# A change to a kernel

A Trainium2 kernel in raw Bass for eight cores. Each change is traced through the code before it is run; then its result is given, and at the end why.

## The inputs

From the reference program:

~~~python
kernel_name = 'mk_prb_d1_jaxref_1024_72dfa4'
~~~

The reference program's inputs, by name, type and shape, before any split over the cores:

~~~text
L0_attn_x: float32 [4, 4096, 1024]
L0_attn_qkv_w: float32 [1024, 3072]
L0_attn_qkv_b: float32 [3072]
L0_attn_rq_w: float32 [1024, 256]
L0_attn_rq_b: float32 [256]
L0_attn_rkv_w: float32 [1024, 512]
L0_attn_rkv_b: float32 [512]
L0_attn_rout_w: float32 [256, 1024]
L0_attn_rout_b: float32 [1024]
L0_attn_out_w: float32 [1024, 1024]
L0_attn_out_b: float32 [1024]
L0_attn_gl_w: float32 [64, 1]
L0_attn_gr_w: float32 [64, 1]
L0_ffn_w_gate: float32 [4096, 1024]
L0_ffn_w_up: float32 [4096, 1024]
L0_ffn_w_down: float32 [1024, 4096]
~~~

## The kernel

This version passes the check below. Parts that the changes do not touch are left out, as marked.

~~~python
import numpy as np
import ml_dtypes
from contextlib import ExitStack
import concourse.bass as bass
import concourse.mybir as mybir
from concourse.bass_utils import run_bass_kernel_spmd
from concourse.alu_op_type import AluOpType as Alu
F32 = mybir.dt.float32
BF16 = mybir.dt.bfloat16
F16 = mybir.dt.float16
I16 = mybir.dt.int16
FP8 = mybir.dt.float8e4
AFT = mybir.ActivationFunctionType
AX = mybir.AxisListType
D = 1024
S = 4096
B = 4
NH = 16
HD = 64
WIN = 128
LD = 256
LH = 4
NLAT = 64
INNER = 4096
T = 2048
NT = 16
NEG = -1.0e9
C_H = 12609024.0
H_OFF = 1536.0
EPS = 1e-5
ARENA0 = 23552
ARENA_CAP = 229376
NXB = 9
def build_nc():
    nc = bass.Bass("TRN2", target_bir_lowering=False)
    def din(name, shape, dt=F32):
        return nc.dram_tensor(name, list(shape), dt, kind="ExternalInput").ap()
# ... lines 38 to 53 left out
    outb_in = din("outb_in", [128, D])
    glgr_in = din("glgr_in", [128, 2, HD])
    identb_in = din("identb_in", [128, 128], BF16)
    identh_in = din("identh_in", [128, 128], F16)
# ... lines 58 to 61 left out
    y = nc.dram_tensor("y", [T, D], F32, kind="ExternalOutput").ap()
    xq_scr = nc.dram_tensor("xq_scr", [NT, 128, D], BF16, kind="Internal").ap()
    attn_scr = nc.dram_tensor("attn_scr", [NT, 128, D], F32, kind="Internal").ap()
    def nbytes(shape, dt):
        size = 1 if dt == FP8 else 2 if dt in (BF16, F16) else 4
        return int(np.prod(shape[1:])) * size
    def AT(name, shape, dt, off):
        assert off % 32 == 0, (name, off)
        assert off + nbytes(shape, dt) <= ARENA_CAP - ARENA0, name
        t = nc.alloc_sbuf_tensor_at(name, list(shape), dt, offset=ARENA0 + off)
        return t.ap()
    cursor = [0]
    def NEXT(name, shape, dt):
        off = cursor[0]
        cursor[0] = (off + nbytes(shape, dt) + 31) // 32 * 32
        return AT(name, shape, dt, off)
    identb = NEXT("identb", [128, 128], BF16)
    identh = NEXT("identh", [128, 128], F16)
    sxr = NEXT("sxr", [128, NT], F32)
    gsc = NEXT("gsc", [128, NT], F32)
    usc = NEXT("usc", [128, NT], F32)
    wsc = NEXT("wsc", [128, 8], F32)
    absS = NEXT("absS", [128, 96], F32)
    stt = NEXT("stt", [128, 4], F32)
    wrow = NEXT("wrow", [128, 4], F32)
    onesf = NEXT("onesf", [128, 130], F32)
    am = NEXT("am", [128, 1], F32)
    t1 = NEXT("t1", [128, 1], F32)
    t3 = NEXT("t3", [128, 1], F32)
    hmax = NEXT("hmax", [128, 128], F32)
    sh_t = NEXT("sh_t", [128, 4], F32)
    dsc_t = NEXT("dsc_t", [128, 4], F32)
    F0 = cursor[0]
    lmask_t = NEXT("lmask_t", [128, 3, 128], BF16)
    latmask_t = NEXT("latmask_t", [128, 16, 64], BF16)
    bins = NEXT("bins", [128, 2], F32)
    qkb = NEXT("qkb", [128, 16], F32)
    rqb = NEXT("rqb", [128, 2], F32)
    rkvb = NEXT("rkvb", [128, 4], F32)
    vb = NEXT("vb", [128, D], F32)
    routb = NEXT("routb", [128, D], F32)
    glgr = NEXT("glgr", [128, 2, HD], F32)
    bvg = NEXT("bvg", [128, NH], F32)
    rbg = NEXT("rbg", [128, NH], F32)
    XN = NEXT("XN", [128, 17, 8, 128], BF16)
    Wqkv = NEXT("Wqkv", [128, 8, 3 * D], BF16)
    Wrq = NEXT("Wrq", [128, 8, LD], BF16)
    Wvg = NEXT("Wvg", [128, 8, NH], BF16)
    Wout = NEXT("Wout", [128, 8, D], BF16)
    RVO = NEXT("RVO", [128, 2, D], BF16)
    RVOg = NEXT("RVOg", [128, 2, NH], BF16)
    ROLL0 = cursor[0]
    q_fm = NEXT("q_fm", [128, 2, 8, 128], BF16)
    rq_fm = NEXT("rq_fm", [128, 2, 128], BF16)
    rkz = NEXT("rkz", [128, 2, 2, 64], BF16)
    k_fm = NEXT("k_fm", [128, 3, 8, 128], BF16)
    vext = NEXT("vext", [128, 3, NH, 66], BF16)
    P = NEXT("P", [128, 2, 4, 256], BF16)
    PT = NEXT("PT", [128, 2, 8, 128], BF16)
    lsf = NEXT("lsf", [128, 4, 64], F32)
    lpb = NEXT("lpb", [128, 256], BF16)
    lpT = NEXT("lpT", [128, 2, 128], BF16)
    slabA = NEXT("slabA", [128, 4, 1024], F32)
    ROLL1 = cursor[0]
    AVs = NEXT("AVs", [128, NH, 66], F32)
    rem = NEXT("rem", [128, D], F32)
    m1 = NEXT("m1", [128, D], BF16)
    m2 = NEXT("m2", [128, D], BF16)
    mixT = NEXT("mixT", [128, 8, 128], BF16)
    OB0 = cursor[0]
    obuf = NEXT("obuf", [128, 2, D], F32)
    XR0 = cursor[0]
    xres = NEXT("xres", [128, 2, D], F32)
    smax = NEXT("smax", [128, 2, 4], F32)
    lm = NEXT("lm", [128, 4], F32)
    lr = NEXT("lr", [128, 4], F32)
    rs = NEXT("rs", [128, NH], F32)
    zt = NEXT("zt", [128, NH], F32)
    et = NEXT("et", [128, NH], F32)
    ga = NEXT("ga", [128, NH], F32)
    gb = NEXT("gb", [128, NH], F32)
    rgl = NEXT("rgl", [128, NH], F32)
    bst = NEXT("bst", [128, 5, 2, 6], F32)
    mvv = NEXT("mvv", [128, 2, 5, 2], F32)
    ve = NEXT("ve", [128, 2, 5], F32)
    sd = NEXT("sd", [128, 2, 5], F32)
    r0 = NEXT("r0", [128, 5], F32)
    tt = NEXT("tt", [128, 5], F32)
    rr = NEXT("rr", [128, 2, 5], F32)
    nm = NEXT("nm", [128, 2, 5], F32)
    amx = NEXT("amx", [128, 5], F32)
    amn = NEXT("amn", [128, 5], F32)
    sq = NEXT("sq", [128, 2, 5], F32)
    xb = AT("xb", [128, NXB, D], F32, ROLL0)
    xnb = AT("xnb", [128, 3, D], BF16, ROLL0 + 4096 * NXB)
    assert ROLL0 + 4096 * NXB + 6144 <= ROLL1
    xqt = AT("xqt", [128, 4, D], BF16, XR0)
    wtmp = AT("wtmp", [128, NH, HD], F32, ROLL1)
    rkvw = AT("rkvw", [128, 8, 2 * LD], BF16, OB0)
    CX0 = OB0 - 3 * 2048 - 4096
    Wrout = AT("Wrout", [128, 2, D], BF16, CX0)
    pooled = AT("pooled", [128, D], BF16, CX0 + 4096)
    pooledT = AT("pooledT", [128, 8, 64], BF16, CX0 + 6144)
    rvz = AT("rvz", [128, 2, 2, 64], BF16, CX0 + 8192)
    poolz = AT("poolz", [128, 196], BF16, CX0 + 8192 + 512)
    WG = AT("WG", [128, 8, INNER], FP8, F0)
    WU = AT("WU", [128, 8, INNER], FP8, F0 + 32768)
    WD = AT("WD", [128, 32, D], FP8, F0 + 65536)
    H = AT("H", [128, 3, INNER], F32, F0 + 98304)
    XQ = AT("XQ", [128, 4, 8, 128], BF16, F0 + 147456)
    slab = AT("slab", [128, 4, 2048], F32, F0 + 155648)
    xh = AT("xh", [128, 2, 32, 128], BF16, F0 + 155648)
    atl = AT("atl", [128, 2, D], F32, F0 + 172032)
    yb = AT("yb", [128, 2, D], F32, F0 + 180224)
    sg_sb = AT("sg_sb", [128, 2, 512], F32, F0 + 188416)
    outb = AT("outb", [128, D], F32, F0 + 192512)
    psum = nc.alloc_psum_tensor("psum", [128, 4096], F32).ap()
    pb = [psum[:, 512 * i:512 * i + 512] for i in range(8)]
    pd = psum[:, 2048:3072]
    es = ExitStack()
    def sem(name):
        return es.enter_context(nc.semaphore(name))
    def sem2(name):
        return [sem(name + "0"), sem(name + "1")]
    pe_done = sem("pe_done")
    act_done = sem("act_done")
    dve_done = sem("dve_done")
    pool_done = sem("pool_done")
    def stage_start(e, n):
        e.wait_ge(pe_done, n)
        e.wait_ge(act_done, n)
        e.wait_ge(dve_done, n)
        e.wait_ge(pool_done, n)
    def stage_end(e, own):
        e.drain().then_inc(own, 1)
    x_in = [sem("x_in%d" % i) for i in range(NXB)]
    const_in = sem("const_in")
    ident_in = sem("ident_in")
    ln_step = sem("ln_step")
    ve_ready = sem("ve_ready")
    mean_ready = sem("mean_ready")
    sd_ready = sem("sd_ready")
    rr_ready = sem("rr_ready")
    z_ready = sem("z_ready")
    sq_ready = sem("sq_ready")
    xn_ready = sem("xn_ready")
    xr_ready = sem("xr_ready")
    xn_used = sem("xn_used")
    xt_mm = sem("xt_mm")
    xqt_mm = sem("xqt_mm")
    x_evac = sem("x_evac")
    xq_evac = sem("xq_evac")
    xq_out = [sem("xq_out%d" % i) for i in range(4)]
    ones_ready = sem("ones_ready")
    wv_in = sem("wv_in")
    wq_in = sem("wq_in")
    gd_step = sem("gd_step")
    GROUPS = [list(range(0, 5))] + [list(range(a, a + 4))
                                    for a in range(5, 33, 4)]
    NG = len(GROUPS)
    def x_src(j):
        if j == 0:
            return x_halo[:, :]
        if j <= NT:
            return x_own[128 * (j - 1):128 * j, :]
        return x_other[128 * (j - 17):128 * (j - 16), :]
    def is_own(j):
        return 1 <= j <= NT
    def sp_ln(e):
        e.dma_start(out=identb[:, :], in_=identb_in[:, :]).then_inc(ident_in, 16)
        e.dma_start(out=identh[:, :], in_=identh_in[:, :]).then_inc(ident_in, 16)
        e.dma_start(out=poolz[:, :], in_=poolz_in[:, :]).then_inc(ident_in, 16)
        for j in range(33):
# ... lines 235 to 246 left out
            if j == 8:
                for dst, src in [
                    (lmask_t[:, :, :], lmask[:, :, :]),
                    (latmask_t[:, :, :], latmask[:, :, :]),
# ... lines 251 to 254 left out
                ]:
                    e.dma_start(out=dst, in_=src).then_inc(const_in, 16)
    def dve_ln(e):
        n = 0
# ... lines 259 to 261 left out
        for g, js in enumerate(GROUPS):
# ... lines 263 to 278 left out
            e.tensor_scalar(out=ve[:, b, 0:m], in0=mvv[:, b, 0:m, 1],
                            scalar1=EPS, scalar2=None,
                            op0=Alu.add).then_inc(ve_ready, 1)
            for k in own:
                e.tensor_scalar(out=xb[:, js[k] % NXB, :],
# ... lines 284 to 298 left out
            e.tensor_scalar(out=tt[:, 0:m], in0=tt[:, 0:m], scalar1=-0.5,
                            scalar2=1.5, op0=Alu.mult,
                            op1=Alu.add).then_inc(ln_step, 1)
            n += 1
            e.wait_ge(ln_step, n)
# ... lines 304 to 312 left out
            if own:
                lo, hi = own[0], own[-1] + 1
                t0 = js[lo] - 1
                for k in range(lo, hi):
                    e.wait_ge(z_ready, js[k])
                    inst = e.reduce_max(amx[:, k:k + 1],
                                        xb[:, js[k] % NXB, :], axis=AX.X,
                                        apply_absolute_value=True)
                inst.then_inc(ln_step, 1)
                n += 1
# ... lines 323 to 345 left out
        def x_copy(j):
            e.wait_ge(xt_mm, j + 1)
            e.copy(XN[:, j, :, :].rearrange("p a n -> p (a n)"),
                   pb[j % 4].bitcast(BF16)).then_inc(x_evac, 1)
        def xq_copy(i):
            e.wait_ge(xqt_mm, i + 1)
            if i >= 4:
                e.wait_ge(xq_out[i % 4], 16 * (i // 4))
            e.activation(out=xqt[:, i % 4, :], in_=pb[6 + i % 2].bitcast(F16),
                         func=AFT.Copy, bias=-H_OFF).then_inc(xq_evac, 1)
# ... lines 356 to 391 left out
    def pe_ln(e):
        e.wait_ge(ident_in, 48)
        for g, js in enumerate(GROUPS):
            for j in js:
                e.wait_ge(xn_ready, j + 1)
                if j <= NT:
# ... lines 398 to 400 left out
                    for c in range(8):
                        sl = slice(128 * c, 128 * c + 128)
                        inst = e.transpose(bank[:, sl], xnb[:, j % 3, sl],
                                           identb[:, :])
                    inst.then_inc(xt_mm, 1)
                if j == 0:
# ... lines 407 to 428 left out
    def pool_ln(e):
# ... lines 430 to 445 left out
        for r in range(10):
            if r < 8:
                row, dst = Wqkv[:, r, 2048:3072], Wvg[:, r, :]
            else:
                row, dst = (vb, routb)[r - 8][:, :], (bvg, rbg)[r - 8][:, :]
            if n:
                e.wait_ge(gd_step, n)
            e.tensor_tensor(
                out=wtmp[:, :, :],
                in0=row.rearrange("p (h d) -> p h d", h=NH),
                in1=glgr[:, 1 if r == 9 else 0, :].unsqueeze(1).broadcast_to(
                    [128, NH, HD]), op=Alu.mult).then_inc(gd_step, 1)
            n += 1
            for w in (32, 16, 8, 4, 2, 1):
                e.wait_ge(gd_step, n)
                out = wtmp[:, :, 0:w] if w > 1 else dst.unsqueeze(2)
                e.tensor_tensor(out=out, in0=wtmp[:, :, 0:w],
                                in1=wtmp[:, :, w:2 * w],
                                op=Alu.add).then_inc(gd_step, 1)
                n += 1
        e.wait_ge(wq_in, 16 * 6)
# ... lines 467 to 508 left out
    e_gate = sem("e_gate")
    m1_done = sem("m1_done")
    m2_done = sem("m2_done")
    mt_mm = sem("mt_mm")
    mt_evac = sem("mt_evac")
    o_mm = sem("o_mm")
    o_evac = sem("o_evac")
    o_out = sem2("o_out")
    def s_view(p):
        return psum[:, 1024 * p:1024 * p + 1024].rearrange(
            "p (b h j) -> p h b j", b=2, h=4)
# ... lines 520 to 535 left out
    def pe_attn(e):
        def qk_chunk(bank, col, half, j):
            for oc in range(4):
                c0 = col + 512 * half + 128 * oc
                for kk in range(8):
                    inst = e.matmul(bank[:, 128 * oc:128 * oc + 128],
                                    Wqkv[:, kk, c0:c0 + 128], XN[:, j, kk, :],
                                    start=(kk == 0), stop=(kk == 7))
            return inst
        def v_chunk(bank, half, j):
            c0 = 2048 + 512 * half
            for kk in range(8):
                inst = e.matmul(bank[:, :], XN[:, j, kk, :],
                                Wqkv[:, kk, c0:c0 + 512],
                                start=(kk == 0), stop=(kk == 7))
            return inst
        def vgate_chunk(bank, j):
            for kk in range(8):
                inst = e.matmul(bank[:, 256:272], XN[:, j, kk, :],
                                Wvg[:, kk, :], start=(kk == 0),
                                stop=(kk == 7))
            return inst
        def rq_chunk(bank, j):
            for oc in range(2):
                for kk in range(8):
                    inst = e.matmul(bank[:, 128 * oc:128 * oc + 128],
                                    Wrq[:, kk, 128 * oc:128 * oc + 128],
                                    XN[:, j, kk, :], start=(kk == 0),
                                    stop=(kk == 7))
            return inst
        def scores(t, hh):
            for p in range(2):
                e.matmul(pb[2 * p][:, :], identb[:, :],
                         lmask_t[:, 0, :].unsqueeze(1).broadcast_to(
                             [128, 4, 128]), start=True, stop=False)
                e.matmul(pb[2 * p + 1][:, :], identb[:, :],
                         lmask_t[:, 2 if t == 0 else 1, :].unsqueeze(
                             1).broadcast_to([128, 4, 128]),
                         start=True, stop=False)
            for i in range(4):
                oc = 4 * hh + i
                sl = slice(128 * i, 128 * i + 128)
                for kc in range(2):
                    for p in range(2):
                        rows = slice(64 * p, 64 * p + 64)
                        inst = e.matmul(pb[2 * p + kc][:, sl],
                                        q_fm[rows, t % 2, oc, :],
                                        k_fm[rows, (t + 1 - kc) % 3, oc, :],
                                        start=False, stop=(i == 3))
            inst.then_inc(s_mm, 1)
        def p_turn(t, g):
            bank = pb[4].bitcast(BF16)
            for i in range(4):
                for kc in range(2):
                    o = 128 * (2 * i + kc)
                    inst = e.transpose(bank[:, o:o + 128],
                                       P[:, g % 2, i, 128 * kc:128 * kc + 128],
                                       identb[:, :])
            inst.then_inc(t_mm, 1)
        def values(t, g):
            for i in range(4):
                h = 8 * (g // 2) + 2 * i + g % 2
                for kc in range(2):
                    inst = e.matmul(pb[5][:, 66 * i:66 * i + 66],
                                    PT[:, g % 2, 2 * i + kc, :],
                                    vext[:, (t + 1 - kc) % 3, h, :],
                                    start=(kc == 0), stop=(kc == 1))
            inst.then_inc(a_mm, 1)
        def remote(half):
            for pair in range(2):
                inst = e.matmul(pb[6 + half][:, :], lpT[:, pair, :],
                                RVO[:, pair, 512 * half:512 * half + 512],
                                start=(pair == 0), stop=(pair == 1))
            inst.then_inc(r_mm, 1)
# ... lines 610 to 614 left out
        for c in range(8):
            inst = e.transpose(bank[:, 64 * c:64 * c + 64],
                               pooled[0:64, 128 * c:128 * c + 128],
                               identb[0:64, 0:64])
        inst.then_inc(pl_tr, 1)
        e.wait_ge(k_evac, 1)
# ... lines 621 to 638 left out
        for pair in range(2):
            for half in range(2):
                inst = e.matmul(pb[2 * pair + half][:, :], rvz[:, pair, :, :],
                                Wrout[:, pair, 512 * half:512 * half + 512],
                                start=True, stop=True)
        inst.then_inc(rvo_mm, 1)
        e.wait_ge(k_evac, 3)
        qk_chunk(pb[7], 0, 0, 1).then_inc(q_mm, 1)
        e.wait_ge(k_evac, 4)
        qk_chunk(pb[6], 0, 1, 1).then_inc(q_mm, 1)
        e.wait_ge(q_evac, 1)
        v_chunk(pb[7], 0, 1).then_inc(v_mm, 1)
        e.wait_ge(q_evac, 2)
        v_chunk(pb[6], 1, 1).then_inc(v_mm, 1)
        e.wait_ge(v_evac, 3)
        rq_chunk(pb[7], 1)
        vgate_chunk(pb[7], 1).then_inc(rq_mm, 1)
        for t in range(NT + 1):
            now = t < NT
            nxt = t + 1 < NT
            prev = t >= 1
            if now:
                e.wait_ge(q_evac, 2 * t + 2)
                e.wait_ge(k_evac, 2 * t + 4)
                if prev:
                    e.wait_ge(ex_done, 4 * t)
                else:
                    e.wait_ge(rvo_ready, 1)
                scores(t, 0)
                e.wait_ge(rq_evac, t + 2)
                e.wait_ge(v_evac, 2 * t + 4)
                e.wait_ge(r_evac, 2 * t)
                e.matmul(pb[6][:, 0:256], identb[:, :],
                         latmask_t[:, t, :].unsqueeze(1).broadcast_to(
                             [128, 4, 64]), start=True, stop=False)
                for oc in range(2):
                    inst = e.matmul(pb[6][:, 128 * oc:128 * oc + 128],
                                    rq_fm[:, oc, :], rkz[:, oc, :, :],
                                    start=False, stop=(oc == 1))
                inst.then_inc(ls_mm, 1)
            if nxt:
                qk_chunk(pb[7], 1024, 0, t + 2).then_inc(k_mm, 1)
                e.wait_ge(lsub, t + 1)
                qk_chunk(pb[6], 1024, 1, t + 2).then_inc(k_mm, 1)
            if now:
                e.wait_ge(ex_done, 4 * t + 1)
                e.wait_ge(pt_evac, 4 * t)
                p_turn(t, 0)
            if nxt:
                e.wait_ge(k_evac, 2 * t + 5)
                qk_chunk(pb[7], 0, 0, t + 2).then_inc(q_mm, 1)
            if now:
                e.wait_ge(ex_done, 4 * t + 2)
                e.wait_ge(pt_evac, 4 * t + 1)
                p_turn(t, 1)
                e.wait_ge(a_evac, 4 * t)
                values(t, 0)
                scores(t, 1)
            if prev:
                e.wait_ge(m1_done, t)
                e.wait_ge(m2_done, t)
                for half in range(2):
                    if half == 0 and nxt:
                        e.wait_ge(k_evac, 2 * t + 6)
                    elif half == 0 and now:
                        e.wait_ge(lsub, t + 1)
                    elif half == 0:
                        e.wait_ge(r_evac, 2 * t)
                    elif nxt:
                        e.wait_ge(q_evac, 2 * t + 3)
                    else:
                        e.wait_ge(rq_evac, t + 2)
                    for c in range(4):
                        f = slice(512 * half + 128 * c,
                                  512 * half + 128 * c + 128)
                        dst = pb[6 + half][:, 128 * c:128 * c + 128]
                        e.matmul(dst, m1[:, f], identb[:, :],
                                 start=True, stop=False)
                        inst = e.matmul(dst, m2[:, f], identb[:, :],
                                        start=False, stop=True)
                    inst.then_inc(mt_mm, 1)
            if now:
                e.wait_ge(pt_evac, 4 * t + 2)
                e.wait_ge(a_evac, 4 * t + 1)
                values(t, 1)
                e.wait_ge(lnorm, t + 1)
                bank = pb[4].bitcast(BF16)
                e.transpose(bank[:, 0:128], lpb[:, 0:128], identb[:, :])
                e.transpose(bank[:, 128:256], lpb[:, 128:256],
                            identb[:, :]).then_inc(lt_mm, 1)
            if nxt:
                if prev:
                    e.wait_ge(mt_evac, 2 * t - 1)
                else:
                    e.wait_ge(k_evac, 2 * t + 6)
                qk_chunk(pb[6], 0, 1, t + 2).then_inc(q_mm, 1)
            if prev:
                e.wait_ge(mt_evac, 2 * t)
                for half in range(2):
                    if half == 1 and nxt:
                        e.wait_ge(q_evac, 2 * t + 4)
                    for kk in range(8):
                        inst = e.matmul(pb[7 - half][:, :], mixT[:, kk, :],
                                        Wout[:, kk,
                                             512 * half:512 * half + 512],
                                        start=(kk == 0), stop=(kk == 7))
                    inst.then_inc(o_mm, 1)
            if now:
                e.wait_ge(ex_done, 4 * t + 3)
                e.wait_ge(lt_evac, t + 1)
                p_turn(t, 2)
            if nxt:
                if prev:
                    e.wait_ge(o_evac, 2 * t - 1)
                else:
                    e.wait_ge(q_evac, 2 * t + 3)
                v_chunk(pb[7], 0, t + 2).then_inc(v_mm, 1)
            if now:
                if prev:
                    e.wait_ge(o_evac, 2 * t)
                else:
                    e.wait_ge(q_evac, 2 * t + 4)
                remote(0)
                e.wait_ge(ex_done, 4 * t + 4)
                e.wait_ge(pt_evac, 4 * t + 3)
                p_turn(t, 3)
                e.wait_ge(a_evac, 4 * t + 2)
                values(t, 2)
                if nxt:
                    e.wait_ge(v_evac, 2 * t + 5)
                else:
                    e.wait_ge(o_evac, 2 * t - 1)
                remote(1)
            if nxt:
                e.wait_ge(r_evac, 2 * t + 1)
                v_chunk(pb[6], 1, t + 2).then_inc(v_mm, 1)
            if now:
                e.wait_ge(pt_evac, 4 * t + 4)
                e.wait_ge(a_evac, 4 * t + 3)
                values(t, 3)
# ... lines 779 to 788 left out
        e.matmul(pb[4][0:1, 0:3], onesf[:, 0:1], stt[:, 0:3],
                 start=True, stop=True).then_inc(abs_tot, 1)
        e.wait_ge(abs_row, 1)
        e.matmul(pb[5][:, 0:3], onesf[0:1, 1:129], wrow[0:1, 0:3],
                 start=True, stop=True).then_inc(abs_tot, 1)
    def dve_attn(e):
        def k_copy(bank, half, j):
            e.wait_ge(k_mm, 2 * j + half + 1)
            e.tensor_tensor(
                out=k_fm[:, j % 3, 4 * half:4 * half + 4, :],
                in0=bank.rearrange("p (a n) -> p a n", a=4),
                in1=qkb[:, 8 + 4 * half:12 + 4 * half].unsqueeze(
                    2).broadcast_to([128, 4, 128]),
                op=Alu.add).then_inc(k_evac, 1)
        def q_copy(bank, half, t):
            e.wait_ge(q_mm, 2 * t + half + 1)
            e.scalar_tensor_tensor(
                out=q_fm[:, t % 2, 4 * half:4 * half + 4, :],
                in0=bank.rearrange("p (a n) -> p a n", a=4), scalar=0.125,
                in1=qkb[:, 4 * half:4 * half + 4].unsqueeze(
                    2).broadcast_to([128, 4, 128]),
                op0=Alu.mult, op1=Alu.add).then_inc(q_evac, 1)
        def v_copy(bank, half, j):
            e.wait_ge(v_mm, 2 * j + half + 1)
            sl = slice(512 * half, 512 * half + 512)
            e.tensor_tensor(
                out=vext[:, j % 3, 8 * half:8 * half + 8, 0:64],
                in0=bank.rearrange("p (h d) -> p h d", h=8),
                in1=vb[:, sl].rearrange("p (h d) -> p h d", h=8),
                op=Alu.add).then_inc(v_evac, 1)
        def rq_copy(bank, n, j, q, g):
            e.wait_ge(rq_mm, n + 1)
            last = None
            if j is not None:
                last = e.tensor_tensor(out=vext[:, j % 3, :, 65],
                                       in0=bank[:, 256:272], in1=bvg[:, :],
                                       op=Alu.add)
            if g:
                last = e.tensor_tensor(out=rgl[:, :], in0=bank[:, 272:288],
                                       in1=rbg[:, :], op=Alu.add)
            if q:
                last = e.scalar_tensor_tensor(
                    out=rq_fm[:, :, :],
                    in0=bank[:, 0:256].rearrange("p (a n) -> p a n", a=2),
                    scalar=0.125, in1=rqb[:, :].unsqueeze(2).broadcast_to(
                        [128, 2, 128]), op0=Alu.mult, op1=Alu.add)
            last.then_inc(rq_evac, 1)
        def row_max(t, g):
            e.wait_ge(s_mm, 2 * t + g // 2 + 1)
            e.tensor_reduce(out=smax[:, g % 2, :], in_=s_view(g % 2),
                            axis=AX.XY, op=Alu.max,
                            negate=True).then_inc(mx_done, 1)
        def pt_copy(t, g):
            e.wait_ge(t_mm, 4 * t + g + 1)
            if 4 * t + g >= 2:
                e.wait_ge(a_mm, 4 * t + g - 1)
            e.tensor_copy(PT[:, g % 2, :, :].rearrange("p a n -> p (a n)"),
                          pb[4].bitcast(BF16)).then_inc(pt_evac, 1)
# ... lines 847 to 850 left out
        for half in range(2):
# ... lines 852 to 865 left out
        for oc in range(2):
            for p in range(2):
                rows = slice(64 * p, 64 * p + 64)
                e.tensor_scalar(out=rkz[rows, oc, p, :],
                                in0=pb[5][rows, 64 * oc:64 * oc + 64],
                                scalar1=rkvb[rows, oc:oc + 1], scalar2=None,
                                op0=Alu.add)
                inst = e.tensor_scalar(
                    out=rvz[rows, oc, p, :],
                    in0=pb[5][rows, 128 + 64 * oc:192 + 64 * oc],
                    scalar1=rkvb[rows, 2 + oc:3 + oc], scalar2=None,
                    op0=Alu.add)
        inst.then_inc(rkz_ready, 1)
        rq_copy(pb[6], 0, 0, False, False)
        k_copy(pb[7], 0, 1)
        k_copy(pb[6], 1, 1)
# ... lines 882 to 884 left out
        v_copy(pb[6], 1, 1)
        rq_copy(pb[7], 1, 1, True, False)
        e.wait_ge(rvo_ready, 1)
        for pair in range(2):
            if pair:
                e.wait_ge(rvo_step, 3)
            e.tensor_tensor(
                out=obuf[:, 0, :].rearrange("p (h d) -> p h d", h=NH),
                in0=RVO[:, pair, :].rearrange("p (h d) -> p h d", h=NH),
                in1=glgr[:, 1, :].unsqueeze(1).broadcast_to([128, NH, HD]),
                op=Alu.mult).then_inc(rvo_step, 1)
            e.wait_ge(rvo_step, 3 * pair + 1)
            e.tensor_reduce(
                out=zt[:, :],
                in_=obuf[:, 0, :].rearrange("p (h d) -> p h d", h=NH),
                axis=AX.X, op=Alu.add).then_inc(rvo_step, 1)
            e.wait_ge(rvo_step, 3 * pair + 2)
            e.tensor_copy(RVOg[:, pair, :], zt[:, :]).then_inc(rvo_step, 1)
        def o_copy(half, k):
            e.wait_ge(o_mm, 2 * k + half + 1)
            sl = slice(512 * half, 512 * half + 512)
            e.tensor_tensor(out=obuf[:, k % 2, sl], in0=pb[7 - half][:, :],
                            in1=xres[:, k % 2, sl],
                            op=Alu.add).then_inc(o_evac, 1)
        def r_copy(half, t):
            e.wait_ge(r_mm, 2 * t + half + 1)
            sl = slice(512 * half, 512 * half + 512)
            e.tensor_tensor(out=rem[:, sl], in0=pb[6 + half][:, :],
                            in1=routb[:, sl], op=Alu.add).then_inc(r_evac, 1)
        gs = 0
        for t in range(NT + 1):
            now = t < NT
            nxt = t + 1 < NT
            prev = t >= 1
            if prev:
                e.wait_ge(a_evac, 4 * t)
                e.reciprocal(out=rs[:, :],
                             in_=AVs[:, :, 64]).then_inc(gstep, 1)
                gs += 1
                e.wait_ge(gstep, gs)
                if t == 1:
                    e.tensor_scalar(out=rs[:, :], in0=rs[:, :],
                                    scalar1=bins[:, 0:1], scalar2=None,
                                    op0=Alu.mult).then_inc(gstep, 1)
                    gs += 1
                    e.wait_ge(gstep, gs)
                e.tensor_tensor(out=zt[:, :], in0=AVs[:, :, 65], in1=rs[:, :],
                                op=Alu.mult).then_inc(gstep, 1)
                gs += 1
                e.wait_ge(gstep, gs)
                e.tensor_tensor(out=zt[:, :], in0=zt[:, :], in1=rgl[:, :],
                                op=Alu.add).then_inc(z_gate, 1)
            if now:
                row_max(t, 0)
            if prev:
                e.wait_ge(e_gate, t)
                e.tensor_scalar(out=et[:, :], in0=et[:, :], scalar1=1.0,
                                scalar2=None, op0=Alu.add).then_inc(gstep, 1)
                gs += 1
                e.wait_ge(gstep, gs)
                e.reciprocal(out=zt[:, :], in_=et[:, :]).then_inc(gstep, 1)
                gs += 1
                e.wait_ge(gstep, gs)
                e.tensor_scalar(out=gb[:, :], in0=zt[:, :], scalar1=-1.0,
                                scalar2=1.0, op0=Alu.mult, op1=Alu.add)
                e.tensor_tensor(out=ga[:, :], in0=zt[:, :], in1=rs[:, :],
                                op=Alu.mult).then_inc(gstep, 1)
                gs += 1
            if now:
                e.wait_ge(ls_mm, t + 1)
                lsc = pb[6][:, 0:256].rearrange("p (h l) -> p h l", h=4)
                e.tensor_reduce(out=lm[:, :], in_=lsc, axis=AX.X,
                                op=Alu.max).then_inc(lmx_done, 1)
                e.wait_ge(lmx_done, t + 1)
                e.tensor_tensor(out=lsf[:, :, :], in0=lsc,
                                in1=lm[:, :].unsqueeze(2).broadcast_to(
                                    [128, 4, 64]),
                                op=Alu.subtract).then_inc(lsub, 1)
                row_max(t, 1)
            if nxt:
                k_copy(pb[7], 0, t + 2)
            if prev:
                e.wait_ge(gstep, gs)
                if t >= 2:
                    e.wait_ge(mt_mm, 2 * (t - 1))
                e.tensor_tensor(
                    out=m1[:, :].rearrange("p (h d) -> p h d", h=NH),
                    in0=AVs[:, :, 0:64], in1=ga[:, :].unsqueeze(
                        2).broadcast_to([128, NH, HD]),
                    op=Alu.mult).then_inc(m1_done, 1)
            if now:
                pt_copy(t, 0)
            if prev:
                e.tensor_tensor(
                    out=m2[:, :].rearrange("p (h d) -> p h d", h=NH),
                    in0=rem[:, :].rearrange("p (h d) -> p h d", h=NH),
                    in1=gb[:, :].unsqueeze(2).broadcast_to([128, NH, HD]),
                    op=Alu.mult).then_inc(m2_done, 1)
            if nxt:
                k_copy(pb[6], 1, t + 2)
                q_copy(pb[7], 0, t + 1)
            if now:
                pt_copy(t, 1)
                e.wait_ge(lexp, t + 1)
                e.reduce_sum(lr[:, :], lsf[:, :, :],
                             axis=AX.X).then_inc(lstep, 1)
                e.wait_ge(lstep, 2 * t + 1)
                e.reciprocal(out=lm[:, :], in_=lr[:, :]).then_inc(lstep, 1)
                e.wait_ge(lstep, 2 * t + 2)
                if t == 0:
                    e.tensor_scalar(out=lm[:, :], in0=lm[:, :],
                                    scalar1=bins[:, 1:2], scalar2=None,
                                    op0=Alu.mult).then_inc(gstep, 1)
                    gs += 1
                    e.wait_ge(gstep, gs)
                else:
                    e.wait_ge(lt_mm, t)
                e.tensor_tensor(
                    out=lpb[:, :].rearrange("p (h l) -> p h l", h=4),
                    in0=lsf[:, :, :], in1=lm[:, :].unsqueeze(2).broadcast_to(
                        [128, 4, 64]), op=Alu.mult).then_inc(lnorm, 1)
                row_max(t, 2)
                row_max(t, 3)
                e.wait_ge(lt_mm, t + 1)
                if prev:
                    e.wait_ge(rq_mm, t + 2)
                e.tensor_copy(lpT[:, :, :].rearrange("p a n -> p (a n)"),
                              pb[4].bitcast(BF16)[:, 0:256]
                              ).then_inc(lt_evac, 1)
            if nxt:
                q_copy(pb[6], 1, t + 1)
            if prev:
                k = t - 1
                e.wait_ge(xr_in[k % 2], 16 * (k // 2 + 1))
                if k >= 2:
                    e.wait_ge(o_out[k % 2], 16 * (k // 2))
                o_copy(0, k)
                o_copy(1, k)
            if now:
                pt_copy(t, 2)
            if nxt:
                v_copy(pb[7], 0, t + 2)
            if now:
                r_copy(0, t)
                pt_copy(t, 3)
                r_copy(1, t)
            if nxt:
                v_copy(pb[6], 1, t + 2)
            if now:
                rq_copy(pb[7], t + 2, t + 2 if nxt else None, nxt, True)
        e.wait_ge(abs_done, 96)
        e.reduce_sum(stt[:, 0:1], absS[:, 0:32], axis=AX.X)
        e.reduce_sum(stt[:, 1:2], absS[:, 32:64], axis=AX.X)
        e.reduce_sum(stt[:, 2:3], absS[:, 64:96],
                     axis=AX.X).then_inc(abs_sum, 1)
        e.wait_ge(abs_tot, 1)
        e.tensor_copy(wrow[0:1, 0:3], pb[4][0:1, 0:3]).then_inc(abs_row, 1)
        e.wait_ge(abs_tot, 2)
        e.tensor_scalar(out=wsc[:, 3:6], in0=pb[5][:, 0:3],
                        scalar1=1.0 / (D * INNER), scalar2=1e-5,
                        op0=Alu.mult, op1=Alu.max).then_inc(gstep, 1)
        gs += 1
        e.wait_ge(gstep, gs)
        e.reciprocal(out=wsc[:, 0:3], in_=wsc[:, 3:6])
        e.tensor_scalar(out=gsc[:, :], in0=sxr[:, :], scalar1=wsc[:, 3:4],
                        scalar2=None, op0=Alu.mult)
        e.tensor_scalar(out=usc[:, :], in0=sxr[:, :], scalar1=wsc[:, 4:5],
                        scalar2=None, op0=Alu.mult)
    def act_attn(e):
        def slab_sum(idx):
            e.wait_ge(ab_in[idx % 4], 16 * (idx // 4 + 1))
            e.activation(out=slabA[:, idx % 4, :], in_=slabA[:, idx % 4, :],
                         func=AFT.Abs,
                         accum_out=absS[:, idx:idx + 1]).then_inc(abs_done, 1)
        def exps(t, g):
            n = 4 * t + g
            e.wait_ge(mx_done, n + 1)
            if n >= 2:
                e.wait_ge(t_mm, n - 1)
            for i in range(4):
                inst = e.activation(
                    out=P[:, g % 2, i, :].rearrange("p (b j) -> p b j", b=2),
                    in_=s_view(g % 2)[:, i, :, :], func=AFT.Exp,
                    bias=smax[:, g % 2, i:i + 1], scale=1.0)
            inst.then_inc(ex_done, 1)
        def values_copy(t, g):
            e.wait_ge(a_mm, 4 * t + g + 1)
            if g == 0 and t >= 1:
                e.wait_ge(m1_done, t)
            h0 = 8 * (g // 2) + g % 2
            e.copy(AVs[:, h0:h0 + 7:2, :],
                   pb[5][:, 0:264].rearrange("p (i c) -> p i c", i=4)
                   ).then_inc(a_evac, 1)
        e.wait_ge(rvo_mm, 1)
        for b in range(4):
            inst = e.copy(RVO[:, b // 2, 512 * (b % 2):512 * (b % 2) + 512],
                          pb[b][:, :])
        inst.then_inc(rvo_ready, 1)
        for t in range(NT + 1):
            now = t < NT
            prev = t >= 1
            if prev:
                e.wait_ge(z_gate, t)
                e.activation(out=et[:, :], in_=zt[:, :], func=AFT.Exp,
                             scale=-1.0).then_inc(e_gate, 1)
            if now:
                exps(t, 0)
                e.wait_ge(lsub, t + 1)
                e.activation(out=lsf[:, :, :], in_=lsf[:, :, :],
                             func=AFT.Exp).then_inc(lexp, 1)
                exps(t, 1)
                slab_sum(6 * t)
                values_copy(t, 0)
            if prev:
                for half in range(2):
                    e.wait_ge(mt_mm, 2 * t - 1 + half)
                    if half == 0 and t >= 2:
                        e.wait_ge(o_mm, 2 * (t - 1))
                    e.copy(mixT[:, 4 * half:4 * half + 4, :].rearrange(
                        "p a n -> p (a n)"),
                        pb[6 + half][:, :]).then_inc(mt_evac, 1)
            if now:
                values_copy(t, 1)
                exps(t, 2)
                exps(t, 3)
                slab_sum(6 * t + 1)
                slab_sum(6 * t + 2)
                slab_sum(6 * t + 3)
                values_copy(t, 2)
                slab_sum(6 * t + 4)
                values_copy(t, 3)
                slab_sum(6 * t + 5)
    def pool_attn(e):
        for s in range(3):
            e.memset(vext[:, s, :, 64:65], 1.0)
        e.memset(rkz[:, :, :, :], 0.0)
        e.memset(rvz[:, :, :, :], 0.0).then_inc(init_ready, 1)
        for k in range(NT):
            e.wait_ge(o_evac, 2 * k + 2)
            e.dma_start(out=attn_scr[k, :, :],
                        in_=obuf[:, k % 2, :]).then_inc(o_out[k % 2], 16)
        e.wait_ge(o_out[0], 16 * 8)
        e.wait_ge(o_out[1], 16 * 8)
    GRP = 3
    slab_in = [sem("slab_in%d" % i) for i in range(4)]
    slab_round = sem("slab_round")
    slab_clip = sem("slab_clip")
    xqf_in = [sem("xqf_in%d" % i) for i in range(4)]
    ht_mm = sem("ht_mm")
    ht_evac = sem("ht_evac")
    g_mm = sem("g_mm")
    u_mm = sem("u_mm")
    silu_ready = sem("silu_ready")
    h_ready = sem("h_ready")
    hmax_ready = sem("hmax_ready")
    hs_step = sem("hs_step")
    hs_ready = sem("hs_ready")
    hround = sem("hround")
    d_mm = sem("d_mm")
    fin_in = sem2("fin_in")
    fin_done = sem("fin_done")
    fin_bias = sem("fin_bias")
    outb_ready = sem("outb_ready")
    y_out = sem2("y_out")
    def gu_no(t, nt):
        return GRP * nt + t if t < GRP else 8 * t + nt
    def ht_no(t, g):
        return 4 * t + g
    def slab_ints(idx):
        return slab[:, idx % 4, :].bitcast(I16).rearrange(
            "p (n two) -> p n two", two=2)[:, :, 0]
    def sp_ffn(e):
        e.dma_start(out=outb[:, :], in_=outb_in[:, :]).then_inc(outb_ready, 16)
        for t in range(4):
            e.dma_start(out=XQ[:, t, :, :].rearrange("p a n -> p (a n)"),
                        in_=xq_scr[t, :, :]).then_inc(xqf_in[t], 16)
        for idx in range(48):
            mat, sl = divmod(idx, 32)
            if mat == 0:
                nt, piece = divmod(sl, 4)
                src = (wg_l, wu_l)[piece // 2][2 * nt + piece % 2, :, :]
# ... lines 1166 to 1184 left out
        def round_slab(idx):
            mat = 2 if idx >= 32 else (idx % 4) // 2
            e.wait_ge(slab_in[idx % 4], 16 * (idx // 4 + 1))
            e.activation(out=slab_ints(idx), in_=slab[:, idx % 4, :],
                         func=AFT.Copy,
                         scale=wsc[:, mat:mat + 1]).then_inc(slab_round, 1)
        def silu(t, nt):
            i = gu_no(t, nt)
            e.wait_ge(g_mm, i + 1)
            if i >= 2:
                e.wait_ge(h_ready, i - 1)
            e.activation(out=sg_sb[:, i % 2, :], in_=pb[i % 2][:, :],
                         func=AFT.Silu,
                         scale=gsc[:, t:t + 1]).then_inc(silu_ready, 1)
        def round_h(t):
            e.wait_ge(hs_ready, t + 1)
            for g in range(4):
                hp = H[:, t % 3, 1024 * g:1024 * g + 1024]
                e.activation(out=hp, in_=hp, func=AFT.Copy,
                             scale=sh_t[:, t % 4:t % 4 + 1],
                             bias=C_H).then_inc(hround, 1)
# ... lines 1206 to 1222 left out
    def dve_ffn(e):
        def clip_slab(idx):
            e.wait_ge(slab_round, idx + 1)
            ints = slab_ints(idx)
            if idx < 32:
                nt, piece = divmod(idx, 4)
                k0 = 4 * (piece % 2)
                dst = (WG, WU)[piece // 2][:, k0:k0 + 4,
                                           512 * nt:512 * nt + 512]
                ints = ints.rearrange("p (a n) -> p a n", a=4)
            else:
                dst = WD[:, 2 * (idx - 32):2 * (idx - 32) + 2, :]
                ints = ints.rearrange("p (a n) -> p a n", a=2)
            e.tensor_scalar(out=dst, in0=ints, scalar1=1.0, scalar2=-1.0,
                            op0=Alu.min, op1=Alu.max,
                            saturate=False).then_inc(slab_clip, 1)
        def evac_h(t, g):
            n = ht_no(t, g)
            e.wait_ge(ht_mm, n + 1)
            if g == 0 and t >= 2:
                e.wait_ge(d_mm, t - 1)
            e.tensor_scalar(
                out=xh[:, t % 2, 8 * g:8 * g + 8, :].rearrange(
                    "p a n -> p (a n)"),
                in0=pb[6 + n % 2].bitcast(F16), scalar1=H_OFF, scalar2=None,
                op0=Alu.subtract).then_inc(ht_evac, 1)
        def gated(t, nt):
            i = gu_no(t, nt)
            hp = H[:, t % 3, 512 * nt:512 * nt + 512]
            e.wait_ge(silu_ready, i + 1)
            e.wait_ge(u_mm, i + 1)
            e.scalar_tensor_tensor(
                out=hp, in0=pb[2 + i % 2][:, :], scalar=usc[:, t:t + 1],
                in1=sg_sb[:, i % 2, :], op0=Alu.mult,
                op1=Alu.mult).then_inc(h_ready, 1)
            e.wait_ge(h_ready, i + 1)
            e.reduce_max(hmax[:, 8 * t + nt:8 * t + nt + 1], hp, axis=AX.X,
                         apply_absolute_value=True).then_inc(hmax_ready, 1)
        def scales(t):
            e.wait_ge(hmax_ready, gu_no(t, 7) + 1)
# ... lines 1263 to 1276 left out
        def final(k):
            e.wait_ge(d_mm, k + 1)
            e.wait_ge(fin_bias, k + 1)
            if k >= 2:
                e.wait_ge(y_out[k % 2], 16 * (k // 2))
            e.scalar_tensor_tensor(
                out=yb[:, k % 2, :], in0=pd[:, :],
                scalar=dsc_t[:, k % 4:k % 4 + 1], in1=atl[:, k % 2, :],
                op0=Alu.mult, op1=Alu.add).then_inc(fin_done, 1)
        for idx in range(4):
            clip_slab(idx)
# ... lines 1288 to 1339 left out
        def down(k):
            e.wait_ge(ht_evac, ht_no(k, 3) + 1)
            if k >= 1:
                e.wait_ge(fin_done, k)
            for kc in range(32):
                e.matmul(pd[:, 0:512], xh[:, k % 2, kc, :], WD[:, kc, 0:512],
                         start=(kc == 0), stop=(kc == 31))
                inst = e.matmul(pd[:, 512:1024], xh[:, k % 2, kc, :],
                                WD[:, kc, 512:1024],
                                start=(kc == 0), stop=(kc == 31))
            inst.then_inc(d_mm, 1)
# ... lines 1351 to 1371 left out
    def pool_ffn(e):
        e.wait_ge(outb_ready, 16)
        for k in range(NT):
            e.wait_ge(fin_in[k % 2], 16 * (k // 2 + 1))
            e.tensor_tensor(out=atl[:, k % 2, :], in0=atl[:, k % 2, :],
                            in1=outb[:, :], op=Alu.add).then_inc(fin_bias, 1)
            e.wait_ge(fin_done, k + 1)
            e.dma_start(out=y[128 * k:128 * k + 128, :],
                        in_=yb[:, k % 2, :]).then_inc(y_out[k % 2], 16)
        e.wait_ge(y_out[0], 16 * 8)
        e.wait_ge(y_out[1], 16 * 8)
    def sync_program(e):
        sp_ln(e)
        stage_start(e, 1)
        sp_attn(e)
        stage_start(e, 2)
        sp_ffn(e)
    def vector_program(e):
        dve_ln(e)
        stage_end(e, dve_done)
        stage_start(e, 1)
        dve_attn(e)
        stage_end(e, dve_done)
        stage_start(e, 2)
        dve_ffn(e)
    def scalar_program(e):
        act_ln(e)
        stage_end(e, act_done)
        stage_start(e, 1)
        act_attn(e)
        stage_end(e, act_done)
        stage_start(e, 2)
        act_ffn(e)
    def tensor_program(e):
        pe_ln(e)
        stage_end(e, pe_done)
        stage_start(e, 1)
        pe_attn(e)
        stage_end(e, pe_done)
        stage_start(e, 2)
        pe_ffn(e)
    def gpsimd_program(e):
        pool_ln(e)
        stage_end(e, pool_done)
        stage_start(e, 1)
        pool_attn(e)
        stage_end(e, pool_done)
        stage_start(e, 2)
        pool_ffn(e)
# ... lines 1421 to 1432 left out
    before = np.where(c >= r, 0.0, NEG)
# ... lines 1434 to 1450 left out
def _build_inputs(inputs):
# ... lines 1452 to 1468 left out
    def gate_up_slabs(m):
        t = m.T.reshape(2, 4, 128, 8, 512).transpose(3, 0, 2, 1, 4)
        return np.ascontiguousarray(t).reshape(16, 128, 2048)
# ... lines 1472 to 1476 left out
    def rows(b):
        return np.ascontiguousarray(np.broadcast_to(b, (128, b.size)))
    def columns(b):
        return np.ascontiguousarray(b.reshape(-1, 128).T)
    glgr = np.ascontiguousarray(np.broadcast_to(
        np.stack([gl_w[:, 0], gr_w[:, 0]]), (128, 2, 64)))
    identb = np.eye(128, dtype=f).astype(ml_dtypes.bfloat16)
    identh = np.eye(128, dtype=np.float16)
    poolz = np.zeros((128, 196), f)
# ... lines 1486 to 1488 left out
    shared = dict(qkv_w=qkv_w, rq_w=rq_w, rkv_w=rkv_w, rout_w=rout_w,
# ... lines 1490 to 1492 left out
                  routb_in=rows(rout_b), outb_in=rows(out_b),
                  glgr_in=glgr, identb_in=identb, identh_in=identh,
                  poolz_in=poolz)
    in_maps = []
    for core in range(8):
# ... lines 1498 to 1513 left out
def kernel(**inputs):
    in_maps = _build_inputs(inputs)
    if _nc_cache[0] is None:
        _nc_cache[0] = build_nc()
    nc = _nc_cache[0]
    res = run_bass_kernel_spmd(nc, in_maps, core_ids=list(range(8)))
    out = np.empty((B, S, D), np.float32)
    for core in range(8):
        b, h = core // 2, core % 2
        out[b, 2048 * h:2048 * h + 2048] = res.results[core]["y"]
    return out
~~~

## The check

Each version is built for the chip and then run in the instruction-level simulator with its race detector on. The run must end, and the outputs must be finite and agree with the reference within bounds. A version can fail by a data race, a semaphore race, a deadlock, NaN or inf, wrong values, a read of memory that it has not written, or a refusal by the build. The simulator fills memory that was never written with NaN and refuses most reads of bytes that still belong to an earlier tile.

## Change 1, to the kernel above

~~~diff
--- before.py
+++ after.py
@@ -125,8 +125,7 @@
     ROLL1 = cursor[0]
     AVs = NEXT("AVs", [128, NH, 66], F32)
     rem = NEXT("rem", [128, D], F32)
-    m1 = NEXT("m1", [128, D], BF16)
-    m2 = NEXT("m2", [128, D], BF16)
+    m1 = NEXT("m1", [128, 2, D], BF16)
     mixT = NEXT("mixT", [128, 8, 128], BF16)
     OB0 = cursor[0]
     obuf = NEXT("obuf", [128, 2, D], F32)
@@ -696,7 +695,6 @@
                 scores(t, 1)
             if prev:
                 e.wait_ge(m1_done, t)
-                e.wait_ge(m2_done, t)
                 for half in range(2):
                     if half == 0 and nxt:
                         e.wait_ge(k_evac, 2 * t + 6)
@@ -711,11 +709,9 @@
                     for c in range(4):
                         f = slice(512 * half + 128 * c,
                                   512 * half + 128 * c + 128)
-                        dst = pb[6 + half][:, 128 * c:128 * c + 128]
-                        e.matmul(dst, m1[:, f], identb[:, :],
-                                 start=True, stop=False)
-                        inst = e.matmul(dst, m2[:, f], identb[:, :],
-                                        start=False, stop=True)
+                        dst = pb[6 + half].bitcast(BF16)[
+                            :, 128 * c:128 * c + 128]
+                        inst = e.transpose(dst, m1[:, t % 2, f], identb[:, :])
                     inst.then_inc(mt_mm, 1)
             if now:
                 e.wait_ge(pt_evac, 4 * t + 2)
@@ -965,21 +961,25 @@
                 k_copy(pb[7], 0, t + 2)
             if prev:
                 e.wait_ge(gstep, gs)
-                if t >= 2:
-                    e.wait_ge(mt_mm, 2 * (t - 1))
+                rem3 = rem[:, :].rearrange("p (h d) -> p h d", h=NH)
                 e.tensor_tensor(
-                    out=m1[:, :].rearrange("p (h d) -> p h d", h=NH),
-                    in0=AVs[:, :, 0:64], in1=ga[:, :].unsqueeze(
+                    out=rem3, in0=rem3, in1=gb[:, :].unsqueeze(
                         2).broadcast_to([128, NH, HD]),
-                    op=Alu.mult).then_inc(m1_done, 1)
+                    op=Alu.mult).then_inc(m2_done, 1)
             if now:
                 pt_copy(t, 0)
             if prev:
                 e.tensor_tensor(
-                    out=m2[:, :].rearrange("p (h d) -> p h d", h=NH),
-                    in0=rem[:, :].rearrange("p (h d) -> p h d", h=NH),
-                    in1=gb[:, :].unsqueeze(2).broadcast_to([128, NH, HD]),
+                    out=AVs[:, :, 0:64], in0=AVs[:, :, 0:64],
+                    in1=ga[:, :].unsqueeze(2).broadcast_to([128, NH, HD]),
                     op=Alu.mult).then_inc(m2_done, 1)
+                e.wait_ge(m2_done, 2 * t)
+                if t >= 3:
+                    e.wait_ge(mt_mm, 2 * (t - 2))
+                e.tensor_tensor(
+                    out=m1[:, t % 2, :].rearrange("p (h d) -> p h d", h=NH),
+                    in0=AVs[:, :, 0:64], in1=rem3,
+                    op=Alu.add).then_inc(m1_done, 1)
             if nxt:
                 k_copy(pb[6], 1, t + 2)
                 q_copy(pb[7], 0, t + 1)
@@ -1102,7 +1102,8 @@
                         e.wait_ge(o_mm, 2 * (t - 1))
                     e.copy(mixT[:, 4 * half:4 * half + 4, :].rearrange(
                         "p a n -> p (a n)"),
-                        pb[6 + half][:, :]).then_inc(mt_evac, 1)
+                        pb[6 + half].bitcast(BF16)[:, 0:512]
+                        ).then_inc(mt_evac, 1)
             if now:
                 values_copy(t, 1)
                 exps(t, 2)
~~~

### Trace

1. The diff, hunk by hunk.
 - Allocation: `m1` and `m2`, each [128, D] BF16, become one `m1` [128, 2, D] BF16.
 - `pe_attn`: `e.wait_ge(m2_done, t)` goes.
 - `pe_attn`: per chunk, two accumulating matmuls against `identb` become one `e.transpose` of `m1[:, t % 2, f]` into a BF16 view of banks 6 and 7.
 - `dve_attn`: `rem` is scaled by `gb` in place before `pt_copy(t, 0)`. After it, `AVs[:, :, 0:64]` is scaled by `ga` in place, then added to `rem` into `m1[:, t % 2, :]`. `m2_done` counts twice per tile. The slot wait is `mt_mm >= 2 * (t - 2)` from t=3.
 - `act_attn`: the `mixT` copy reads 512 BF16 elements instead of 512 fp32.

2. Layout. Before: 2048 + 2048 bytes; after: 2 * 1024 * 2 = 4096. `mixT`, `OB0` and everything later keep their addresses. `CX0 = OB0 - 10240` is the start of `rem`. `Wrout` (4096 bytes) covers `rem`, `pooled` covers m1 slot 0, `pooledT` covers 1024 bytes of slot 1, and `rvz` starts at `mixT`. Does the first m1 write, at t=1 into slot 1, hit a live `pooledT`? Its use precedes the `rvo_mm` matmuls on PE; DVE has waited on `rvo_ready` and on later PE counts before then. Slot 0, over `pooled`, is first written at t=2, later still. Closed. No printed line still names `m2`; `sp_attn` is left out.

3. Semaphore counts. `m2_done` gets two increments per t in 1..16, both from DVE. At t=1 the wait is 2, at t=8 it is 16, at t=16 it is 32: each is met exactly by that iteration's second product. No printed waiter other than DVE remains. `m1_done` is still one per tile, so PE's `m1_done >= t` and ACT's `m1_done >= t` keep their counts. `mt_mm` still gains 2 per tile (the `inst` of each half is its fourth transpose).

4. Slot reuse. At t=3 slot 1 was last read by PE at t=1, whose two increments make `mt_mm` = 2 = 2*(3-2). At t=8 the wait is 12, the total through t=6. At t=16 it is 28, through t=14. The Trainium skill's TensorE page says MATMULs start and complete in program order, and a transpose is a MATMUL there, so the last increment covers the earlier chunks. At t=2 slot 0 has no earlier m1 reader. Closed.

5. Can the in-place product on `rem` start before `r_copy(1, t-1)` has landed? For t < 16, DVE has waited on `ls_mm >= t + 1`; PE issues that after `e.wait_ge(r_evac, 2 * t)`, which counts both r_copies of t-1. For t=16 `now` is false and no ls_mm wait exists. There the last r_copy precedes the reciprocal, the zt and the gate instructions on DVE, and `e.wait_ge(gstep, gs)` waits for the completion of `ga`, a later instruction on the same in-order engine. The VectorE page warns that a DRAIN alone does not make a same-engine read safe, and names a semaphore as the remedy; one is present, on a later instruction. Closed.

6. `gb` and `ga`. `gb` has no increment, but `ga` follows it and raises gstep, and the `gstep` wait stands in front of both products. Both are read only after it.

7. Add inputs. The `rem` product, `pt_copy(t, 0)` and the `AVs` product run, then `m2_done >= 2t` waits for both products. The add then reads both results. At t=16 `pt_copy` is skipped, so the two products are neighbours, on disjoint buffers. Read-after-write closed by that wait.

8. `AVs` against ACT. DVE waits `a_evac >= 4 * t` before any use of tile t-1. ACT's next write, `values_copy(t, 0)`, has `if g == 0 and t >= 1: e.wait_ge(m1_done, t)`. `m1_done` is now on the add, the last reader, which itself waited for the in-place write. Columns 64 and 65 were read earlier in the iteration and are not touched by the product. Later `values_copy` calls come behind g=0 on ACT. Closed.

9. `rem` overwritten at the same t: `r_copy(0, t)` waits `r_mm >= 2t + 1`. PE raises that after `m1_done >= t`, so the add has finished reading. The dropped `m2_done` wait on PE therefore loses nothing, because `m1_done` now comes after both m2_done increments.

10. Does moving m1_done behind `pt_copy(t, 0)` close a cycle? `pt_copy(t, 0)` needs `p_turn(t, 0)`, which stands on PE before the m1_done wait and needs `ex_done >= 4t + 1` and `pt_evac >= 4t`. ACT raises that ex_done in `exps(t, 0)`, before `values_copy(t, 0)`. `a_mm >= 4t - 1` comes from `values(t-1, 2)`. PE's `k_evac >= 2t + 5` comes from `k_copy(pb[7], 0, t + 2)`, before the products. PE's `k_evac >= 2t + 6` stands after the m1_done wait, and DVE serves it after the add. `mt_mm >= 2(t-2)` is two iterations old. No cycle.

11. Transpose operands. Input [128,128] BF16, identity BF16, output BF16 in PSUM: the PSUM page says transposes write the input dtype uncast. Chunk c starts at byte 256c, unit step, 128 elements, so pairs are aligned words. Chunks fill bytes 0 to 1023 of the bank. ACT reads `[:, 0:512]` BF16, exactly those bytes, into [128, 512] of `mixT`; a narrow PSUM read at element alignment is legal. Half 0 goes to bank 6, half 1 to bank 7, with the old waits before each.

12. A BF16 transpose clears the bank's bits and never accumulates. Is a group open in bank 6 or 7 across it? The latent scores and key chunks were finished and evacuated before; following `qk_chunk`, Wout, v and remote groups all begin with `start=True`. Closed.

13. Values. Before: bf16(AV*ga) + bf16(rem*gb), turned and rounded to bf16. After: the fp32 products are added and rounded once, then turned exactly. The layout `m1.T` is the same as `matmul(dst, m1, identb)`. Accuracy does not fall.

14. Removed wait `mt_mm >= 2 * (t - 1)` on DVE: it guarded only single-buffered m1 and m2. `obuf` writes have their own `o_mm` and `o_out` waits. Nothing else printed leans on it.

15. Weighing: no fault was found. The riskiest new access is the in-place write of `AVs` shared with ACT, closed by `a_evac >= 4 * t` before and `m1_done` on the add after. The forecast is that the version passes.

Verdict before the run: it passes the check (chance of passing: 93 in 100).

### Result

The version passed the check. It also gave the right result on a Trainium2 chip.

## Why change 1 passed

A near version failed with a data race:

~~~text
RaceCondition: Single-core race (core 0)
WRITE(rkvw_118) without proper synchronization with prior op WRITE(poolz_123) that updates ident_in to 48, but this WRITE only waited on ident_in >= 0. Both are SDMA packets (numbered per (queue, engine) ring, over the whole run, in the order their producers registered them): prior is packets on HWDGE queue of SP (qSPDynamicHW) engines 0,1,2,3,4,5,6,7,8,9,10,11,12,13,14,15 (#2 on engine 0); current is packets on SWDGE queue 0 (qPoolDynamic) engines 0,1,2,3,4,5,6,7,8,9,10,11,12,13,14,15 (#3 on engine 0): different DMA queues, and nothing but a waited semaphore orders packets across queues. Reme [cut]
[cut]
~~~

From that version to this one:

~~~diff
--- before.py
+++ after.py
@@ -126,5 +126,5 @@
     AVs = NEXT("AVs", [128, NH, 66], F32)
     rem = NEXT("rem", [128, D], F32)
-    m1 = NEXT("m1", [128, D], BF16)
+    m1 = NEXT("m1", [128, 2, D], BF16)
     mixT = NEXT("mixT", [128, 8, 128], BF16)
     OB0 = cursor[0]
@@ -158,5 +158,5 @@
     wtmp = AT("wtmp", [128, NH, HD], F32, ROLL1)
     rkvw = AT("rkvw", [128, 8, 2 * LD], BF16, OB0)
-    CX0 = OB0 - 2 * 2048 - 4096
+    CX0 = OB0 - 3 * 2048 - 4096
     Wrout = AT("Wrout", [128, 2, D], BF16, CX0)
     pooled = AT("pooled", [128, D], BF16, CX0 + 4096)
@@ -712,5 +712,5 @@
                         dst = pb[6 + half].bitcast(BF16)[
                             :, 128 * c:128 * c + 128]
-                        inst = e.transpose(dst, m1[:, f], identb[:, :])
+                        inst = e.transpose(dst, m1[:, t % 2, f], identb[:, :])
                     inst.then_inc(mt_mm, 1)
             if now:
@@ -975,8 +975,8 @@
                     op=Alu.mult).then_inc(m2_done, 1)
                 e.wait_ge(m2_done, 2 * t)
-                if t >= 2:
-                    e.wait_ge(mt_mm, 2 * (t - 1))
+                if t >= 3:
+                    e.wait_ge(mt_mm, 2 * (t - 2))
                 e.tensor_tensor(
-                    out=m1[:, :].rearrange("p (h d) -> p h d", h=NH),
+                    out=m1[:, t % 2, :].rearrange("p (h d) -> p h d", h=NH),
                     in0=AVs[:, :, 0:64], in1=rem3,
                     op=Alu.add).then_inc(m1_done, 1)
~~~

The riskiest place is the layout. `CX0 = OB0 - 3 * 2048 - 4096` is a hand count of what lies below `OB0`: 4096 bytes of `rem` and three blocks of 2048. The change replaces `m1` and `m2` (2048 bytes each) by `m1 = NEXT("m1", [128, 2, D], BF16)`, 4096 bytes, so the count stays true and no aliased address moves. `poolz`, at `CX0 + 8192 + 512`, occupies `OB0 - 1536` to `OB0 - 1144` (392 bytes), inside `mixT`, below `rkvw` at `OB0`.

The near version had one 2048-byte `m1` and `OB0 - 2 * 2048 - 4096`. `CX0` again equalled the start of `rem`, but `OB0` came 2048 bytes lower. `poolz` then lay at `OB0 + 512` to `OB0 + 904`, inside the 8192 bytes of `rkvw`. The message names that pair: the `rkvw` load on the Pool queue waited on `ident_in >= 0`, while the SP load of `poolz` raises `ident_in` to 48. The rule comes from the message: only a waited semaphore orders packets across queues. The DMA page likewise denies any other order.

The new in-place `AVs` product is held by `a_evac >= 4 * t` before it and by `m1_done` on the add after it.

The trace in hindsight. Step 2 decided the layout: 2048 + 2048 against 4096 bytes, so `OB0` keeps its place. It listed `Wrout`, `pooled`, `pooledT` and `rvz` but not `poolz`, the buffer the near version lost; "everything later keep their addresses" covers it. Its claim that `pooledT` is finished before `rvo_mm` rests partly on left-out lines of `pe_attn`; step 3's waiter count reaches printed lines only. The pass supports both without showing those lines. Steps 3, 4, 8 and 10 settle the slots and the order between engines, and their counts recompute: `mt_mm` 2, 12 and 28 at t = 3, 8 and 16. The correct result on the chip agrees with steps 11 and 13.

To carry over. When a change resizes a buffer below an overlay placed by a hand-written offset, recompute the byte range of every aliased buffer. Check that DMAs on different queues do not come to write overlapping bytes without a waited semaphore between them.
